# Loading the small per-column vectors as rows with an on-chip transpose, and splitting the 127-row weight loads into two transfers

A Trainium2 kernel in raw Bass, reviewed for correctness before it was run.

## The reference

~~~python
import numpy as np
import jax
import jax.numpy as jnp
def _softmax(x, axis=-1):
    return jax.nn.softmax(x, axis=axis)
def _gelu(x):
    return jax.nn.gelu(x, approximate=True)
def _silu(x):
    return jax.nn.silu(x)
def _sigmoid(x):
    return jax.nn.sigmoid(x)
def _layernorm(x, axis=-1, eps=1e-05):
    m = jnp.mean(x, axis=axis, keepdims=True)
    v = jnp.var(x, axis=axis, keepdims=True)
    return (x - m) / jnp.sqrt(v + eps)
def _scatter_add(tgt, idx, src, axis=0):
    return tgt.at[idx].add(src)
def _segment_sum(src, seg, n):
    return jax.ops.segment_sum(src, seg, n)
kernel_name = 'mk_recurrent_d1_jaxref_r4_863e00'
def setup_inputs(seed: int=0):
    np.random.seed(seed)
    _w = jnp.asarray
    def _L0_attn_setup():
        import jax, jax.numpy as jnp
        import numpy as np
        B, S, D, H, DH, FF = (4, 1024, 256, 16, 64, 1024)
        EPS = 1e-06
        def _layer_norm(x, g, b):
            m = jnp.mean(x, axis=-1, keepdims=True)
            v = jnp.mean(jnp.square(x - m), axis=-1, keepdims=True)
            return (x - m) * jax.lax.rsqrt(v + 1e-05) * g + b
        key = jax.random.key(seed)
        ks = jax.random.split(key, 8)
        s = 0.02
        return {'src': jax.random.normal(ks[0], (B, S, D), dtype=jnp.float32), 'Wq': jax.random.normal(ks[1], (D, H * DH), dtype=jnp.float32) * s, 'bq': jnp.zeros((H * DH,), jnp.float32), 'Wk': jax.random.normal(ks[2], (D, H * DH), dtype=jnp.float32) * s, 'bk': jnp.zeros((H * DH,), jnp.float32), 'Wv': jax.random.normal(ks[3], (D, H * DH), dtype=jnp.float32) * s, 'bv': jnp.zeros((H * DH,), jnp.float32), 'Wo': jax.random.normal(ks[4], (H * DH, D), dtype=jnp.float32) * s, 'bo': jnp.zeros((D,), jnp.float32), 'W1': jax.random.normal(ks[5], (D, FF), dtype=jnp.float32) * s, 'b1': jnp.zeros((FF,), jnp.float32), 'W2': jax.random.normal(ks[6], (FF, D), dtype=jnp.float32) * s, 'b2': jnp.zeros((D,), jnp.float32), 'g1': jnp.ones((D,), jnp.float32), 'be1': jnp.zeros((D,), jnp.float32), 'g2': jnp.ones((D,), jnp.float32), 'be2': jnp.zeros((D,), jnp.float32)}
    _L0_attn_in = _L0_attn_setup()
    def _L0_ffn_setup():
        import jax, jax.numpy as jnp
        import numpy as np
        BLOCK = 16
        _GRID = jnp.array([0.0, 0.5, 1.0, 1.5, 2.0, 3.0, 4.0, 6.0], dtype=jnp.float32)
        _MID = jnp.array([0.25, 0.75, 1.25, 1.75, 2.5, 3.5, 5.0], dtype=jnp.float32)
        def fp4_quant_dequant(x):
            shape = x.shape
            xb = x.reshape(shape[:-1] + (shape[-1] // BLOCK, BLOCK))
            scale = jnp.max(jnp.abs(xb), axis=-1, keepdims=True) / 6.0
            scale = jnp.maximum(scale, jnp.float32(1e-12))
            xn = xb / scale
            idx = jnp.searchsorted(_MID, jnp.abs(xn))
            q = _GRID[idx] * jnp.sign(xn) * scale
            return q.reshape(shape)
        def fp4_linear(x, w):
            xq = fp4_quant_dequant(x)
            wq = fp4_quant_dequant(w)
            return jnp.einsum('bsk,nk->bsn', xq, wq)
        key = jax.random.key(seed)
        k1, k2, k3, k4 = jax.random.split(key, 4)
        H, I = (256, 704)
        x = jax.random.normal(k1, (4, 1024, H), dtype=jnp.float32)
        w_gate = jax.random.normal(k2, (I, H), dtype=jnp.float32) * 0.02
        w_up = jax.random.normal(k3, (I, H), dtype=jnp.float32) * 0.02
        w_down = jax.random.normal(k4, (H, I), dtype=jnp.float32) * 0.02
        return {'x': x, 'w_gate': w_gate, 'w_up': w_up, 'w_down': w_down}
    _L0_ffn_in = _L0_ffn_setup()
    _d = {'L0_attn_src': _L0_attn_in['src'], 'L0_attn_Wq': _L0_attn_in['Wq'], 'L0_attn_bq': _L0_attn_in['bq'], 'L0_attn_Wk': _L0_attn_in['Wk'], 'L0_attn_bk': _L0_attn_in['bk'], 'L0_attn_Wv': _L0_attn_in['Wv'], 'L0_attn_bv': _L0_attn_in['bv'], 'L0_attn_Wo': _L0_attn_in['Wo'], 'L0_attn_bo': _L0_attn_in['bo'], 'L0_attn_W1': _L0_attn_in['W1'], 'L0_attn_b1': _L0_attn_in['b1'], 'L0_attn_W2': _L0_attn_in['W2'], 'L0_attn_b2': _L0_attn_in['b2'], 'L0_attn_g1': _L0_attn_in['g1'], 'L0_attn_be1': _L0_attn_in['be1'], 'L0_attn_g2': _L0_attn_in['g2'], 'L0_attn_be2': _L0_attn_in['be2'], 'L0_ffn_w_gate': _L0_ffn_in['w_gate'], 'L0_ffn_w_up': _L0_ffn_in['w_up'], 'L0_ffn_w_down': _L0_ffn_in['w_down']}
    _x0 = _d['L0_attn_src']
    _d['L0_attn_src'] = jax.random.normal(jax.random.fold_in(jax.random.key(seed), 1), (4, 2048, 256), dtype=_x0.dtype)
    del _x0
    return _d
def reference(L0_attn_src, L0_attn_Wq, L0_attn_bq, L0_attn_Wk, L0_attn_bk, L0_attn_Wv, L0_attn_bv, L0_attn_Wo, L0_attn_bo, L0_attn_W1, L0_attn_b1, L0_attn_W2, L0_attn_b2, L0_attn_g1, L0_attn_be1, L0_attn_g2, L0_attn_be2, L0_ffn_w_gate, L0_ffn_w_up, L0_ffn_w_down):
    def _L0_attn_ref(src, Wq, bq, Wk, bk, Wv, bv, Wo, bo, W1, b1, W2, b2, g1, be1, g2, be2):
        import jax, jax.numpy as jnp
        import numpy as np
        B, S, D, H, DH, FF = (4, 1024, 256, 16, 64, 1024)
        EPS = 1e-06
        def _layer_norm(x, g, b):
            m = jnp.mean(x, axis=-1, keepdims=True)
            v = jnp.mean(jnp.square(x - m), axis=-1, keepdims=True)
            return (x - m) * jax.lax.rsqrt(v + 1e-05) * g + b
        b, s = (src.shape[0], src.shape[1])
        q = (src @ Wq + bq).reshape(b, s, H, DH)
        k = (src @ Wk + bk).reshape(b, s, H, DH)
        v = (src @ Wv + bv).reshape(b, s, H, DH)
        Q = jax.nn.elu(q) + 1.0
        K = jax.nn.elu(k) + 1.0
        KV = jnp.einsum('bshd,bshm->bhdm', K, v)
        Z = 1.0 / (jnp.einsum('bshd,bhd->bsh', Q, K.sum(axis=1)) + EPS)
        o = jnp.einsum('bshd,bhdm,bsh->bshm', Q, KV, Z).reshape(b, s, H * DH)
        attn_out = o @ Wo + bo
        x = _layer_norm(src + attn_out, g1, be1)
        y = jax.nn.gelu(x @ W1 + b1, approximate=False) @ W2 + b2
        return _layer_norm(x + y, g2, be2)
    def _L0_ffn_ref(x, w_gate, w_up, w_down):
        import jax, jax.numpy as jnp
        import numpy as np
        BLOCK = 16
        _GRID = jnp.array([0.0, 0.5, 1.0, 1.5, 2.0, 3.0, 4.0, 6.0], dtype=jnp.float32)
        _MID = jnp.array([0.25, 0.75, 1.25, 1.75, 2.5, 3.5, 5.0], dtype=jnp.float32)
        def fp4_quant_dequant(x):
            shape = x.shape
            xb = x.reshape(shape[:-1] + (shape[-1] // BLOCK, BLOCK))
            scale = jnp.max(jnp.abs(xb), axis=-1, keepdims=True) / 6.0
            scale = jnp.maximum(scale, jnp.float32(1e-12))
            xn = xb / scale
            idx = jnp.searchsorted(_MID, jnp.abs(xn))
            q = _GRID[idx] * jnp.sign(xn) * scale
            return q.reshape(shape)
        def fp4_linear(x, w):
            xq = fp4_quant_dequant(x)
            wq = fp4_quant_dequant(w)
            return jnp.einsum('bsk,nk->bsn', xq, wq)
        gate = fp4_linear(x, w_gate)
        y = fp4_linear(x, w_up)
        h = jax.nn.silu(gate) * y
        return fp4_linear(h, w_down)
    x = L0_attn_src
    xn = _layernorm(x, axis=-1)
    s = _L0_attn_ref(xn, L0_attn_Wq, L0_attn_bq, L0_attn_Wk, L0_attn_bk, L0_attn_Wv, L0_attn_bv, L0_attn_Wo, L0_attn_bo, L0_attn_W1, L0_attn_b1, L0_attn_W2, L0_attn_b2, L0_attn_g1, L0_attn_be1, L0_attn_g2, L0_attn_be2)
    g = _silu(_L0_ffn_ref(xn, L0_ffn_w_gate, L0_ffn_w_up, L0_ffn_w_down))
    x = x + s * g
    return x
_drawn_inputs = setup_inputs
def setup_inputs(seed=0):
    import zlib
    import numpy as np
    out = dict(_drawn_inputs(seed))
    spreads = {'L0_attn_bq': (0.0, 0.8),
     'L0_attn_bk': (0.0, 0.8),
     'L0_attn_bv': (0.0, 0.8),
     'L0_attn_bo': (0.0, 0.8),
     'L0_attn_b1': (0.0, 0.8),
     'L0_attn_b2': (0.0, 0.8),
     'L0_attn_g1': (1.0, 0.6),
     'L0_attn_be1': (0.0, 0.8),
     'L0_attn_g2': (1.0, 0.6),
     'L0_attn_be2': (0.0, 0.8)}
    factors = {'L0_attn_Wq': 8.0,
     'L0_attn_Wk': 8.0,
     'L0_attn_Wv': 8.0,
     'L0_attn_Wo': 8.0,
     'L0_attn_W1': 8.0,
     'L0_attn_W2': 8.0,
     'L0_ffn_w_gate': 3.863,
     'L0_ffn_w_up': 3.755,
     'L0_ffn_w_down': 3.736}
    for name, (base, spread) in spreads.items():
        noise = np.random.default_rng([zlib.crc32(name.encode()), seed]).standard_normal(out[name].shape)
        drawn = base * np.exp(spread * noise) if base else spread * noise
        out[name] = jnp.asarray(drawn.astype(out[name].dtype))
    for name, factor in factors.items():
        out[name] = (out[name] * factor).astype(out[name].dtype)
    return out
~~~

## The kernel before

This version passed the check below.

Parts that the change does not touch are left out, as marked.

~~~python
import numpy as np
import concourse.bass as bass
from concourse import mybir
from contextlib import ExitStack
F32 = mybir.dt.float32
F32R = mybir.dt.float32r
ALU = mybir.AluOpType
ACT = mybir.ActivationFunctionType
AX = mybir.AxisListType
NT = 64
NG = NT // 4
D = 256
NB = 4
TB = 16
GRID_LO = float(2 ** 22 + 8)
GRID_MUL = float(2 ** 22)
SHRINK = 1.0 + 3.0 * 2.0 ** -24
LN_EPS = 1e-5
DEN_EPS = 1e-6
HALF = 352
CHUNKS = ((0, 4), (4, 8), (8, 11))
GU_PLACE = {(0, 1): 0, (0, 0): 1, (1, 0): 2, (3, 0): 3, (2, 0): 4, (3, 1): 5}
GQ_PLACE = {(1, 1): 0, (2, 1): 1}
SIGNALS = (
    "A_xT", "A_k", "A_G", "A_b1w", "A_bvwo", "A_wT", "A_ksm", "A_kv", "A_M",
    "A_wsh", "A_wTh", "A_xTh", "A_Kh", "A_xh", "A_e", "A_qc", "A_gt0", "A_mh",
    "cv", "A_one", "A_wk0", "A_b1c", "A_nm", "A_wsl", "A_wTl", "A_xTl", "A_K", "A_Kl1", "A_st", "A_xn", "A_qv", "A_qr", "A_bvm", "A_bvc",
    "A_ks", "A_gt1", "A_kvc", "A_Mc", "A_ml",
    "cp", "A_rs", "A_Kl0", "A_xl", "A_wk1", "A_wq", "A_wv", "A_qi", "A_qp",
    "xqT", "q", "guG", "guQ", "hT", "dw", "dn", "dt", "zt", "zs", "at", "f", "h", "x1T",
    "qr", "qe", "th", "hqc", "xqc", "xqTh", "hTh", "dc", "zc", "zh", "gth", "x1Th", "ge", "geh", "xn", "lnan", "lnbn",
    "hb0", "sel", "Q", "hu", "hh", "hmx", "hsc", "hrd", "xmx", "xsc", "xrd", "xqTl", "hTl", "zi", "zq", "zl", "gb",
    "x1Tl", "gel", "lna", "lnb", "fo",
    "hin", "hout", "xin", "xout", "lnap", "lnbp", "lnbs", "us", "xab", "xnb", "vb2",
    "wraw", "wk0", "wk1", "bk", "wgr", "wdr", "vec", "row", "wqr", "wv", "x0", "x1", "m0", "m1", "kst", "xs0", "xs1", "xtl", "mld", "out0", "out1",
)
# ... lines 37 to 42 left out
            self.e.wait_ge(sem, n)
def f(ap):
    return ap.bitcast(F32)
def bcast(v, n):
    return v.unsqueeze(0).broadcast_to([128, n])
def mm3(e, outp, lh, ll, rh, rl, start, stop, check=False):
    e.matmul(outp, lh, rh, start=start, stop=False, skip_group_check=check)
    e.matmul(outp, lh, rl, start=False, stop=False, skip_group_check=check)
    return e.matmul(outp, ll, rh, start=False, stop=stop, skip_group_check=check)
def gate_up_rows():
    rows = []
    for s in range(4):
        lo, r = (s // 2) * HALF, 0
        while r < HALF:
            at = s * HALF + r
            n = min(128 - at % 128, HALF - r)
            rows.append((at // 128, at % 128, n, s % 2, lo + r))
            r += n
    return rows
def build(nc, src, Wq, bq, Wk, bk, Wv, bv, Wo, bo, W1, b1, W2, b2, g1, be1, g2, be2,
# ... lines 63 to 65 left out
    m_dram = nc.dram_tensor("m_scratch", [NB, 2, 128, 8 * D], F32, kind="Internal").ap()
    xt_dram = nc.dram_tensor("xt_scratch", [NG, 2, 128, 1024], F32, kind="Internal").ap()
    ks_dram = nc.dram_tensor("ks_scratch", [NB, 128, 256], F32, kind="Internal").ap()
    ctx = ExitStack()
    with ctx:
        S = {n: ctx.enter_context(nc.semaphore("s_" + n)) for n in SIGNALS}
        def pb(name, cols):
            return ctx.enter_context(nc.psum_tensor(name, [128, cols], F32))
        QH, AC, GU = pb("QH", 1024), pb("AC", 1024), pb("GU", 1024)
        TT, DN = pb("TT", 512), pb("DN", 512)
        def sb(name, shape, dt=F32, scope=ctx):
            return scope.enter_context(nc.sbuf_tensor(name, shape, dt))
        wqh, wql = sb("wqh", [128, 2, 1024], F32R), sb("wql", [128, 2, 1024], F32R)
        w1h, w1l = sb("w1h", [128, 2, 1024], F32R), sb("w1l", [128, 2, 1024], F32R)
        w2h, w2l = sb("w2h", [128, 8, D], F32R), sb("w2l", [128, 8, D], F32R)
        wgh, wgl = sb("wgh", [128, 2, 1408], F32R), sb("wgl", [128, 2, 1408], F32R)
        wdh, wdl = sb("wdh", [128, 6, D], F32R), sb("wdl", [128, 6, D], F32R)
        vec = {n: sb("v_" + n, [128, D]) for n in ("bo", "g1", "be1", "b2", "g2", "be2")}
        b1c = sb("b1c", [128, 8])
        g1c, be1c = sb("g1c", [128, 2]), sb("be1c", [128, 2])
        ident = sb("ident", [128, 128])
        neg1 = sb("neg1", [128, 1])
        nhalf = sb("nhalf", [128, 4])
        mv = sb("mv", [128, NT, 2])
        rstd, nmr = sb("rstd", [128, NT]), sb("nmr", [128, NT])
        A = ExitStack()
        wkh, wkl = sb("wkh", [128, 2, 1024], F32R, A), sb("wkl", [128, 2, 1024], F32R, A)
        Ex = sb("ex", [128, 1024], F32, A)
        wv_s, wo_s = sb("wv_s", [128, 2, 1024], F32, A), sb("wo_s", [128, 8, D], F32, A)
        bvwo = sb("bvwo", [128, 8, D], F32, A)
        bvc = sb("bvc", [128, 8], F32, A)
        R = ExitStack()
        raw = sb("raw", [128, 2816], F32, R)
        R.close()
        sb("rawpad", [128, 1408], F32, A)
        m32_even = sb("m320", [128, 2, D], F32, A)
        sb("rawrest", [128, 896], F32, A)
        m32 = [m32_even, sb("m321", [128, 2, D], F32, A)]
        K_alt = sb("kah", [128, 1024], F32R, A), sb("kal", [128, 1024], F32R, A)
        gt = sb("gt", [128, 2, 1024], F32, A)
# ... lines 106 to 109 left out
        X = [sb(f"xa{i}", [128, 4, D], F32, A) for i in range(2)]
        U = [sb(f"u{i}", [128, 1024], F32, A) for i in range(2)]
# ... lines 112 to 125 left out
        XN = sb("XN", [128, 4, D])
        xa, HC = sb("xa", [128, 512]), sb("hc", [128, 704])
        XC = sb("xc", [128, 512])
# ... lines 129 to 134 left out
        EG = [sb(f"eg{i}", [128, 512]) for i in range(2)]
# ... lines 136 to 138 left out
        HB = [sb(f"hb{i}", [128, 736]) for i in range(3)]
# ... lines 140 to 146 left out
        RH = [sb(f"rh{i}", [128, 512], F32R) for i in range(4)]
        RL = [sb(f"rl{i}", [128, 512], F32R) for i in range(4)]
# ... lines 149 to 182 left out
        W_LATER = {1: (Wq, wqh, wql, 2), 2: (W1, w1h, w1l, 2), 3: (W2, w2h, w2l, 8)}
        WSL = (4, 6, 8, 10)
        WSH = (4, 5, 7, 8)
# ... lines 186 to 223 left out
        HU_ORDER = ((0, 1), (0, 0), (1, 0), (1, 1), (2, 1), (3, 0), (2, 0), (3, 1))
# ... lines 225 to 228 left out
        def _(e):
            w = Waits(e)
            def load_x(g):
                if g >= 2:
                    w.wait_ge(S["A_xn"], 4 * (g - 2) + 4)
                    w.wait_ge(S["A_xT"], 2 * (g - 2) + 2)
                    w.wait_ge(S["A_xh"], 4 * (g - 2) + 4)
                    w.wait_ge(S["A_xl"], 4 * (g - 2) + 4)
                e.dma_start(X[g % 2][:], src_t[g]).then_inc(S[f"x{g % 2}"], 16)
            load_x(0)
            wk_src = Wk.rearrange("(t p) n -> p t n", p=128)
            wk_dst = raw2.rearrange("p (t n) -> p t n", t=2)
            for half in range(2):
                c = half * 512
                e.dma_start(wk_row[:, c:c + 512], bcast(Wk[D - 1, c:c + 512], 512)).then_inc(S[f"wk{half}"], 16)
                e.dma_start(wk_dst[:, 0, c:c + 512], wk_src[:, 0, c:c + 512]).then_inc(S[f"wk{half}"], 16)
                e.dma_start(wk_dst[0:127, 1, c:c + 512], wk_src[0:127, 1, c:c + 512]).then_inc(S[f"wk{half}"], 16)
                if half == 0:
                    e.dma_start(wk_dst[127:128, 1, :], bk.unsqueeze(0)).then_inc(S["bk"], 16)
            load_x(1)
            for i in range(NT + 2):
                if i in load_at:
                    n = load_at[i]
                    wt, _, _, t = W_LATER[n]
                    w.wait_ge(S["A_wsh"], WSH[n - 1])
                    w.wait_ge(S["A_wsl"], WSL[n - 1])
                    if n == 3:
                        w.wait_ge(S["A_b1w"], 1)
                    if n == 1:
                        w.wait_ge(S["A_wk0"], 2)
                        w.wait_ge(S["A_wk1"], 2)
                        wq_src, wq_dst = wt.rearrange("(t p) n -> p t n", p=128), raw2.rearrange("p (t n) -> p t n", t=2)
                        e.dma_start(wq_row, bcast(wt[D - 1], 1024)).then_inc(S["wqr"], 16)
                        e.dma_start(wq_dst[:, 0, :], wq_src[:, 0, :]).then_inc(S["wqr"], 16)
                        e.dma_start(wq_dst[0:127, 1, :], wq_src[0:127, 1, :]).then_inc(S["wqr"], 16)
                        e.dma_start(wq_dst[127:128, 1, :], bq.unsqueeze(0)).then_inc(S["wqr"], 16)
                    else:
                        e.dma_start(raw2.rearrange("p (t n) -> p t n", t=t),
                                    wt.rearrange("(t p) n -> p t n", p=128)).then_inc(S["wraw"], 16)
                if i == 0:
                    e.dma_start(g1c[:], g1.rearrange("(t p) -> p t", p=128), allow_slow_non_contiguous=True).then_inc(S["vec"], 16)
                    e.dma_start(be1c[:], be1.rearrange("(t p) -> p t", p=128), allow_slow_non_contiguous=True).then_inc(S["vec"], 16)
                    e.dma_start(b1c[:], b1.rearrange("(j p) -> p j", p=128), allow_slow_non_contiguous=True).then_inc(S["vec"], 16)
                    e.dma_start(bvc[:], bv.rearrange("(j p) -> p j", p=128), allow_slow_non_contiguous=True).then_inc(S["vec"], 16)
                if i == 2:
                    e.dma_start(wv_row, bcast(Wv[D - 1], 1024)).then_inc(S["wv"], 16)
                    e.dma_start(wv_s[:], Wv.rearrange("(t p) n -> p t n", p=128)).then_inc(S["wv"], 16)
                    e.dma_start(wo_s[:], Wo.rearrange("(j p) n -> p j n", p=128)).then_inc(S["wv"], 16)
                if i == 34:
                    for n, v in (("bo", bo), ("g1", g1), ("be1", be1), ("b2", b2), ("g2", g2), ("be2", be2)):
                        e.dma_start(vec[n][:], bcast(v, D)).then_inc(S["row"], 16)
                if i == 8:
                    w.wait_ge(S["A_wsh"], WSH[3])
                    w.wait_ge(S["A_wsl"], WSL[3])
                    for t, p, n, up, r in gate_up_rows():
                        e.dma_start(rw3[p:p + n, t, :], (wg, wu)[up][r:r + n, :]).then_inc(S["wgr"], 16)
                if i == 17:
                    w.wait_ge(S["A_wT"], 4)
                    e.dma_start(rd3, wd.rearrange("(t p) k -> p t k", p=128)).then_inc(S["wdr"], 16)
                if i % 4 == 0 and 1 <= i // 4 and i // 4 + 1 < NG:
                    load_x(i // 4 + 1)
                if i % 2 == 1 and i < NT:
                    pr = i // 2
                    w.wait_ge(S["A_xTh"], pr + 1)
                    w.wait_ge(S["A_xTl"], pr + 1)
                    for part, v in enumerate((xth, xtl)):
                        e.dma_start(xt_dram[pr // 2, part, :, (pr % 2) * 512:(pr % 2 + 1) * 512],
# ... lines 296 to 300 left out
                if 8 <= i % TB <= 11 and i > TB:
# ... lines 302 to 304 left out
                    for part in range(2):
                        e.dma_start(m_dram[b, part, :, r * 512:(r + 1) * 512],
                                    f(m_buf(b, r)[part])).then_inc(S[f"m{r % 2}"], 16)
            w.wait_ge(S["A_k"], 2 * NT)
            w.wait_ge(S["A_K"], 2 * NT)
            e.dma_start(Xb[0][:], src_t[0]).then_inc(S["x0"], 16)
# ... lines 311 to 354 left out
        def _(e):
            w = Waits(e)
            def turn_x(pr):
# ... lines 358 to 361 left out
                w.wait_ge(S["A_xTh"], pr)
                w.wait_ge(S["A_xTl"], pr)
                for kt in range(2):
                    for t in range(2):
                        last = e.transpose(TT[:, kt * 256 + t * 128:kt * 256 + (t + 1) * 128],
                                           X[g % 2][:, t0 + t, kt * 128:(kt + 1) * 128], ident[:])
                last.then_inc(S["A_xT"], 1)
            def k_half(i, half):
                pr, o = i // 2, (i % 2) * 128
                h, l = xth[pr % 2], xtl[pr % 2]
                c = half * 512
                w.wait_ge(S["A_xTh"], pr + 1)
                w.wait_ge(S["A_xTl"], pr + 1)
                w.wait_ge(S["A_wsh"], 2 * half + 2)
                w.wait_ge(S["A_wsl"], 2 * half + 2)
                w.wait_ge(S["A_K"], 2 * (i - 1) + half + 1)
                for kt in range(2):
                    last = mm3(e, QH[:, c:c + 512], h[:, kt, o:o + 128], l[:, kt, o:o + 128],
                               wkh[:, kt, c:c + 512], wkl[:, kt, c:c + 512], kt == 0, kt == 1)
                last.then_inc(S["A_k"], 1)
            def g_half(i, half):
                first, last_t = i % TB == 0, i % TB == TB - 1
# ... lines 384 to 388 left out
                    w.wait_ge(S["A_gt0"], i // TB)
                    w.wait_ge(S["A_gt1"], i // TB)
                w.wait_ge(S["A_Kh"], 2 * i + half + 1)
                w.wait_ge(S["A_Kl1" if half else "A_Kl0"], i + 1)
                for kt, bank in ((0, AC), (1, GU)):
                    last = mm3(e, bank[:, c:c + 512], xnh[i % 2][:, kt * 128:(kt + 1) * 128],
                               xnl[i % 2][:, kt * 128:(kt + 1) * 128], kh[:, c:c + 512], kl[:, c:c + 512],
                               first, last_t)
                last.then_inc(S["A_G"], 1)
            def be1_w1():
                w.wait_ge(S["wraw"], 16)
                w.wait_ge(S["vec"], 64)
                for j in range(8):
                    for kt in range(2):
                        last = e.matmul(DN[:, j:j + 1], raw2[:, kt * 1024 + j * 128:kt * 1024 + (j + 1) * 128], be1c[:, kt:kt + 1],
                                        start=kt == 0, stop=kt == 1)
                last.then_inc(S["A_b1w"], 1)
            def bv_wo(r):
                w.wait_ge(S["A_bvm"], 3)
                w.wait_ge(S["wv"], 48)
                w.wait_ge(S["A_b1c"], 1)
                w.wait_ge(S["A_bvc"], r)
                for j in (2 * r, 2 * r + 1):
                    last = e.matmul(DN[:, (j % 2) * D:(j % 2 + 1) * D], kvt[:, j, :], wo_s[:, j, :], start=True, stop=True)
                last.then_inc(S["A_bvwo"], 1)
            def turn_w(n):
                tiles, rows, _, _ = weight_turn(n)
                w.wait_ge(S["A_qp"], ((n // 2) if n < 6 else 3) + 1)
                w.wait_ge(S["A_bvc"], 4)
                w.wait_ge(S["A_wTh"], n)
                w.wait_ge(S["A_wTl"], n)
                if n >= 4:
                    w.wait_ge(S["A_Mc"], 8)
                for i, t in enumerate(tiles):
                    last = e.transpose(DN[0:rows, i * 128:(i + 1) * 128], t, ident[:])
                last.then_inc(S["A_wT"], 1)
            def k_sums(b):
                w.wait_ge(S["A_gt1"], b + 1)
                w.wait_ge(S["cp"], 2)
                w.wait_ge(S["A_wTh"], 12 if b else 4)
                w.wait_ge(S["A_wTl"], 12 if b else 4)
                w.wait_ge(S["A_Mc"], 8 * b)
                for j in range(8):
                    last = e.matmul(DN[:, 2 * j:2 * j + 2], gt[:, 1, j * 128:(j + 1) * 128], ident[:, 126:128], start=True, stop=True)
                last.then_inc(S["A_ksm"], 1)
            def kv_map(b, hf):
                bank = map_bank(b, hf)
# ... lines 436 to 439 left out
                if bank is TT:
                    w.wait_ge(S["A_xTh"], NT // 2)
                    w.wait_ge(S["A_xTl"], NT // 2)
                elif hf:
                    w.wait_ge(S["A_kvc"], 4 * b + 2)
                for j in range(4 * hf, 4 * hf + 4):
                    for kt in range(2):
                        last = e.matmul(bank[:, (j % 4) * 128:(j % 4 + 1) * 128], wv_s[:, kt, j * 128:(j + 1) * 128],
                                        gt[:, kt, j * 128:(j + 1) * 128], start=(kt == 0), stop=(kt == 1))
                last.then_inc(S["A_kv"], 1)
            def m_map(b, r):
                bank = map_bank(b, r)
                w.wait_ge(S["A_kvc"], 4 * b + 4)
                if b == NB - 1 and r >= 2:
                    w.wait_ge(S["A_Mc"], 8 * b + 2 * r - 2)
                elif b < NB - 1 and r:
                    w.wait_ge(S["A_Mc"], 8 * b + 2 * r)
                for j in (2 * r, 2 * r + 1):
                    last = e.matmul(bank[:, (j % 2) * D:(j % 2 + 1) * D], kvt[:, j, :], wo_s[:, j, :], start=True, stop=True)
                last.then_inc(S["A_M"], 1)
            def extra_pe(i):
                b, r = i // TB - 1, i % TB
                if i == 5:
                    be1_w1()
                if i in small_pe:
                    bv_wo(small_pe[i])
                if i in turn_at:
                    turn_w(turn_at[i])
                if b >= 0 and r == 2:
                    k_sums(b)
                if b >= 0 and r in (3, 4):
                    kv_map(b, r - 3)
# ... lines 472 to 749 left out
            down(NT - 1)
        @block.scalar
        def _(e):
            w = Waits(e)
            def split_w(n):
                _, hi, _, t = W_LATER[n]
                src_w = raw2.rearrange("p (t n) -> p t n", t=t)
                if n == 1:
                    w.wait_ge(S["A_wq"], 2)
                    w.wait_ge(S["wqr"], 64)
                else:
                    w.wait_ge(S["wraw"], 16 * (n - 1))
                if n == 2:
                    w.wait_ge(S["vec"], 64)
                    for kt in range(2):
                        e.activation(hi[:, kt, :], src_w[:, kt, :], ACT.Identity, scale=g1c[:, kt:kt + 1]).then_inc(S["A_wsh"], 1)
                else:
                    e.activation(hi[:], src_w, ACT.Copy).then_inc(S["A_wsh"], 1)
            def ln_apply(i):
                g = i // 4
                x = X[g % 2][:, i % 4, 0:D - 1]
                w.wait_ge(S["A_rs"], g + 1)
                w.wait_ge(S["A_nm"], g + 1)
                w.wait_ge(S["A_st"], 9 * g + 8)
                e.activation(x, x, ACT.Identity, bias=nmr[:, i:i + 1], scale=rstd[:, i:i + 1]).then_inc(S["A_xn"], 1)
            def wk_hi(half):
                c, rt = half * 512, raw2.rearrange("p (t n) -> p t n", t=2)
                w.wait_ge(S[f"A_wk{half}"], 2)
                w.wait_ge(S["bk"], 16)
                w.wait_ge(S["cp"], 2)
                e.activation(wkh[:, 0, c:c + 512], rt[:, 0, c:c + 512], ACT.Copy).then_inc(S["A_wsh"], 1)
                e.activation(wkh[:, 1, c:c + 512], rt[:, 1, c:c + 512], ACT.Identity, bias=ident[:, 127:128]).then_inc(S["A_wsh"], 1)
            def x_hi(i):
                w.wait_ge(S["A_xn"], i + 1)
                w.wait_ge(S["A_one"], i // 4 + 1)
                if i >= 2:
                    w.wait_ge(S["A_G"], 2 * (i - 2) + 2)
                e.activation(xnh[i % 2][:], X[(i // 4) % 2][:, i % 4, :], ACT.Copy).then_inc(S["A_xh"], 1)
            def k_hi(i, half):
                c = half * 512
                w.wait_ge(S["A_K"], 2 * i + half + 1)
                if i >= 2:
                    w.wait_ge(S["A_G"], 2 * (i - 2) + half + 1)
                e.activation(k_buf(i)[0][:, c:c + 512], U[i % 2][:, c:c + 512], ACT.Copy).then_inc(S["A_Kh"], 1)
            def k_exp(i, half):
                c = half * 512
                w.wait_ge(S["A_k"], 2 * i + half + 1)
                w.wait_ge(S["cv"], 2)
                w.wait_ge(S["A_K"], 2 * (i - 1) + half + 1)
                e.activation(Ex[:, c:c + 512], QH[:, c:c + 512], ACT.Exp, bias=neg1[:, 0:1]).then_inc(S["A_e"], 1)
            def quant_abs(k):
# ... lines 801 to 900 left out
            extra_act(NT + 1)
            extra_act(NT + 2)
            for r in range(4):
                m_hi(NB - 1, r)
            end_of_a(w)
            def q_bank(j):
                return QH[:, (j % 2) * 512:(j % 2 + 1) * 512]
            def q_exp(g, j):
                w.wait_ge(S["q"], 8 * g + j + 1)
                w.wait_ge(S["vec"], 64)
                if j >= 2:
                    w.wait_ge(S["Q"], 8 * g + j - 1)
                else:
                    w.wait_ge(S["dt"], g)
                e.activation(EG[j % 2][:], q_bank(j), ACT.Relu).then_inc(S["qr"], 1)
                w.wait_ge(S["qr"], 8 * g + j + 1)
                e.activation(q_bank(j), q_bank(j), ACT.Exp).then_inc(S["qe"], 1)
            def ring_hi(j, src, sem):
                e.activation(RH[j % 4][:], src, ACT.Copy).then_inc(S[sem], 1)
            def z_hi(g, j):
                w.wait_ge(S["zq"], 8 * g + j + 1)
                if j >= 4:
                    w.wait_ge(S["at"], 8 * g + j - 3)
                else:
                    w.wait_ge(S["f"], 8 * (g - 1) + j + 5)
                ring_hi(j, q_bank(j), "zh")
            def gelu(g, j):
                w.wait_ge(S["h"], 8 * g + j + 1)
                w.wait_ge(S["vec"], 64)
                w.wait_ge(S["A_b1c"], 1)
                e.activation(q_bank(j), q_bank(j), ACT.Gelu, bias=b1c[:, j:j + 1]).then_inc(S["ge"], 1)
            def gelu_hi(g, j):
                w.wait_ge(S["ge"], 8 * g + j + 1)
                if j >= 4:
                    w.wait_ge(S["f"], 8 * g + j - 3)
                else:
                    w.wait_ge(S["at"], 8 * g + j + 5)
                ring_hi(j, q_bank(j), "geh")
# ... lines 939 to 942 left out
            def x_norm(g, t):
                i = 4 * g + t
                w.wait_ge(*bx_done(g))
                w.wait_ge(S["A_nm"], g + 1)
                w.wait_ge(S["A_rs"], g + 1)
                if g:
# ... lines 949 to 1102 left out
                g_tanh(d)
        @block.vector
        def _(e):
            w = Waits(e)
            def split_w(n, m0, m1, t):
                _, hi, lo, _ = W_LATER[n]
                rt = raw2.rearrange("p (t n) -> p t n", t=t)
                if n == 1:
                    w.wait_ge(S["A_wq"], 2)
                    w.wait_ge(S["wqr"], 64)
                else:
                    w.wait_ge(S["wraw"], 16 * (n - 1))
                w.wait_ge(S["A_wsh"], WSH[n])
                if n == 2:
                    e.scalar_tensor_tensor(lo[:, m0, :], rt[:, m0, :], g1c[:, m0:m1], f(hi[:, m0, :]),
                                           ALU.mult, ALU.subtract).then_inc(S["A_wsl"], 1)
                else:
                    e.tensor_tensor(lo[:, m0:m1, :], rt[:, m0:m1, :], f(hi[:, m0:m1, :]), ALU.subtract).then_inc(S["A_wsl"], 1)
            def ln_pair(g, p):
                x = X[g % 2]
                w.wait_ge(*((S["x0"], 16 * (g // 2 + 1)) if g % 2 == 0 else (S["x1"], 16 * (g // 2 + 1))))
                w.wait_ge(S["A_st"], 9 * g)
                for t in (2 * p, 2 * p + 1):
                    e.bn_stats(bst[:, t, :], x[:, t, :]).then_inc(S["A_st"], 1)
            def ln_aggr(g):
                for t in range(4):
                    w.wait_ge(S["A_st"], 9 * g + t + 1)
                    e.bn_aggr(mv[:, 4 * g + t, :], bst[:, t, :]).then_inc(S["A_st"], 1)
                w.wait_ge(S["A_st"], 9 * g + 8)
                w.wait_ge(S["A_rs"], g)
                e.tensor_scalar(vtm[:], mv[:, 4 * g:4 * g + 4, 1], LN_EPS, None, ALU.add).then_inc(S["A_st"], 1)
            def ln_shift(g):
                w.wait_ge(S["A_rs"], g + 1)
                e.scalar_tensor_tensor(nmr[:, 4 * g:4 * g + 4], mv[:, 4 * g:4 * g + 4, 0], -1.0, rstd[:, 4 * g:4 * g + 4],
                                       ALU.mult, ALU.mult).then_inc(S["A_nm"], 1)
            def ones_col(g):
                w.wait_ge(S["A_st"], 9 * g + 8)
                e.memset(X[g % 2][:, :, D - 1:D], 1.0).then_inc(S["A_one"], 1)
            def xT_lo(pr):
                w.wait_ge(S["A_xT"], pr + 1)
                w.wait_ge(S["A_xTh"], pr + 1)
                if pr >= 2:
                    w.wait_ge(S["A_k"], 2 * (2 * pr - 2))
                    w.wait_ge(S[f"xs{pr % 2}"], 32 * (pr // 2))
                e.tensor_tensor(xtl[pr % 2][:], pair(TT[:]), f(xth[pr % 2][:]), ALU.subtract).then_inc(S["A_xTl"], 1)
            def k_lo(i):
                w.wait_ge(S["A_K"], 2 * i + 2)
# ... lines 1150 to 1215 left out
            def g_out(b):
                w.wait_ge(S["A_G"], 2 * TB * (b + 1))
                w.wait_ge(S["A_qr"], 8 if b else 6)
                if b:
                    w.wait_ge(S["A_kv"], 2 * b)
                e.tensor_copy(gt[:, 1, :], GU[:]).then_inc(S["A_gt1"], 1)
                if b == 0:
                    w.wait_ge(S["A_bvwo"], 4)
                    e.memset(kvt[:], 0.0).then_inc(S["A_bvm"], 1)
            def kv_out(b, hf):
                bank = map_bank(b, hf)
                w.wait_ge(S["A_bvm"], 4)
                w.wait_ge(S["A_M"], 4 * b)
                w.wait_ge(S["A_kv"], 2 * b + hf + 1)
                for p in (0, 64):
                    e.tensor_copy(kvt[p:p + 64, 4 * hf:4 * hf + 4, p:p + 64],
                                  bank[p:p + 64, :].rearrange("q (j d) -> q j d", j=4)[:, :, p:p + 64]).then_inc(S["A_kvc"], 1)
            def m_out(b, r):
                bank, k = map_bank(b, r), 4 * b + r
                w.wait_ge(S["A_M"], k + 1)
                w.wait_ge(S["A_bvc"], 4)
                w.wait_ge(S["A_wT"], 4)
                w.wait_ge(S["A_mh"], k - 1)
                w.wait_ge(S["A_ml"], k - 1)
                w.wait_ge(S["A_ks"], 5 * b + 1)
                for j in (2 * r, 2 * r + 1):
                    e.scalar_tensor_tensor(m32[r % 2][:, j % 2, :], bvwo[:, j, :], ksum[:, j:j + 1],
                                           bank[:, (j % 2) * D:(j % 2 + 1) * D], ALU.mult, ALU.add).then_inc(S["A_Mc"], 1)
            def m_lo(b, r):
                k, mo = 4 * b + r, m_buf(b, r)
                w.wait_ge(S["A_Mc"], 2 * k + 2)
                w.wait_ge(S["A_mh"], k + 1)
                e.tensor_tensor(mo[1], m32[r % 2][:].rearrange("p n d -> p (n d)"), f(mo[0]), ALU.subtract).then_inc(S["A_ml"], 1)
            e.memset(neg1[:], -1.0).then_inc(S["cv"], 1)
            e.memset(ksA[:], 0.0).then_inc(S["cv"], 1)
            def wk_less(half):
                c, rt = half * 512, raw2.rearrange("p (t n) -> p t n", t=2)
                w.wait_ge(S[f"wk{half}"], 48)
                for t, rows in ((0, 128), (1, 127)):
                    e.tensor_tensor(rt[0:rows, t, c:c + 512], rt[0:rows, t, c:c + 512], wk_row[0:rows, c:c + 512],
                                    ALU.subtract).then_inc(S[f"A_wk{half}"], 1)
            def wk_lo(half):
                c, rt = half * 512, raw2.rearrange("p (t n) -> p t n", t=2)
                w.wait_ge(S[f"A_wk{half}"], 2)
                w.wait_ge(S["bk"], 16)
                w.wait_ge(S["cp"], 2)
                w.wait_ge(S["A_wsh"], 2 * half + 1)
                e.tensor_tensor(wkl[:, 0, c:c + 512], rt[:, 0, c:c + 512], f(wkh[:, 0, c:c + 512]), ALU.subtract).then_inc(S["A_wsl"], 1)
                w.wait_ge(S["A_wsh"], 2 * half + 2)
                e.scalar_tensor_tensor(wkl[:, 1, c:c + 512], rt[:, 1, c:c + 512], ident[:, 127:128], f(wkh[:, 1, c:c + 512]),
                                       ALU.add, ALU.subtract).then_inc(S["A_wsl"], 1)
            def extra_dve(i):
                b, r = i // TB - 1, i % TB
                if i in t_at:
                    quant_round(t_at[i])
                if i - 1 in split_at:
                    n = split_at[i - 1]
                    m = W_LATER[n][3] // 2
                    split_w(n, 0, m, 2 * m)
                    split_w(n, m, 2 * m, 2 * m)
                if i == 6:
                    w.wait_ge(S["A_b1w"], 1)
                    e.tensor_tensor(b1c[:], b1c[:], DN[:, 0:8], ALU.add).then_inc(S["A_b1c"], 1)
                if i == 5:
                    e.memset(kvt[:], 0.0).then_inc(S["A_bvm"], 1)
                    w.wait_ge(S["A_bvm"], 1)
                    w.wait_ge(S["vec"], 64)
                    for p in (0, 64):
                        e.tensor_copy(kvt[p:p + 64, :, p:p + 64],
                                      bvc[p:p + 64, :].unsqueeze(2).broadcast_to([64, 8, 64])).then_inc(S["A_bvm"], 1)
                if i - 1 in small_pe:
                    bvwo_out(small_pe[i - 1])
                if i - 1 in turn_at:
                    wT_lo(turn_at[i - 1])
                if b >= 0 and r == 2:
                    g_out(b)
# ... lines 1292 to 1633 left out
        def _(e):
            w = Waits(e)
            def rstd_of(g):
                w.wait_ge(S["A_st"], 9 * g + 9)
                w.wait_ge(S["cp"], 3)
                e.tensor_tensor(rstd[:, 4 * g:4 * g + 4], vtm[:], nhalf[:], ALU.pow).then_inc(S["A_rs"], 1)
            def x_lo(i):
                w.wait_ge(S["A_xh"], i + 1)
                w.wait_ge(S["A_one"], i // 4 + 1)
                w.wait_ge(S["A_xn"], i + 1)
                if i >= 2:
                    w.wait_ge(S["A_G"], 2 * (i - 2) + 2)
                e.tensor_tensor(xnl[i % 2][:], X[(i // 4) % 2][:, i % 4, :], f(xnh[i % 2][:]), ALU.subtract).then_inc(S["A_xl"], 1)
            def k_lo(i):
                w.wait_ge(S["A_K"], 2 * i + 1)
                w.wait_ge(S["A_Kh"], 2 * i + 1)
                if i >= 2:
                    w.wait_ge(S["A_G"], 2 * (i - 2) + 1)
                kh, kl = k_buf(i)
                e.tensor_tensor(kl[:, 0:512], U[i % 2][:, 0:512], f(kh[:, 0:512]), ALU.subtract).then_inc(S["A_Kl0"], 1)
            def quant_in(k):
                a, _, nb = quant_w(k)
                w.wait_ge(S["A_qv"], 8 * k + 8)
                e.tensor_tensor(blocks(a), blocks(a), spread(rs_w[k % 3][:, 0:nb], nb), ALU.mult).then_inc(S["A_qi"], 1)
            def quant_out(k):
                a, _, nb = quant_w(k)
                w.wait_ge(S["A_qr"], 2 * k + 2)
                e.tensor_tensor(blocks(a), blocks(a), spread(sn_w[k % 3][:, 0:nb], nb), ALU.mult).then_inc(S["A_qp"], 1)
            e.memset(ident[:], 0.0).then_inc(S["cp"], 1)
            w.wait_ge(S["cp"], 1)
            e.affine_select(out=ident[:], in_=ident[:], compare_op=ALU.not_equal, fill=1.0, base=0,
                            pattern=[[-1, 128]], channel_multiplier=1).then_inc(S["cp"], 1)
            e.memset(nhalf[:], -0.5).then_inc(S["cp"], 1)
            def wk_less(half):
                c, rt = half * 512, raw2.rearrange("p (t n) -> p t n", t=2)
                w.wait_ge(S[f"wk{half}"], 48)
                for t, rows in ((0, 128), (1, 127)):
                    e.tensor_tensor(rt[0:rows, t, c:c + 512], rt[0:rows, t, c:c + 512], wk_row[0:rows, c:c + 512],
                                    ALU.subtract).then_inc(S[f"A_wk{half}"], 1)
            def wq_less(t):
                rows = 127 if t else 128
                wq_raw = raw2[0:rows, t * 1024:(t + 1) * 1024]
                w.wait_ge(S["wqr"], 64)
                e.tensor_tensor(wq_raw, wq_raw, wq_row[0:rows, :], ALU.subtract).then_inc(S["A_wq"], 1)
            def wv_less(t):
                w.wait_ge(S["wv"], 48)
                e.tensor_tensor(wv_s[:, t, :], wv_s[:, t, :], wv_row, ALU.subtract).then_inc(S["A_wv"], 1)
            def extra_pool(i):
                if i in (0, 1):
                    wq_less(i)
                if i in (4, 5):
                    wv_less(i - 4)
# ... lines 1686 to 1806 left out
_INS = ["src", "Wq", "bq", "Wk", "bk", "Wv", "bv", "Wo", "bo", "W1", "b1", "W2", "b2", "g1", "be1", "g2", "be2"]
_FFN = ["w_gate", "w_up", "w_down"]
def kernel(**inputs):
# ... lines 1810 to 1815 left out
    for name in ["L0_attn_" + n for n in _INS] + ["L0_ffn_" + n for n in _FFN]:
        a = _np.ascontiguousarray(inputs[name])
        arrays[f"in_{name}"] = a
        args.append(nc.dram_tensor(f"in_{name}", a.shape, _mybir.dt.from_np(a.dtype), kind="ExternalInput").ap())
    out = nc.dram_tensor("out_0", (4, 2048, 256), _mybir.dt.float32, kind="ExternalOutput").ap()
# ... lines 1821 to 1824 left out
~~~

## The change

The four vectors g1, be1, b1 and bv were read from DRAM with element-sized strided transfers. They now arrive as contiguous 128-element rows in one [20, 128] buffer, TensorE transposes that buffer once into PSUM, and VectorE copies the result into a shared `cols` tile whose slices replace the four old tiles. The 127-row loads of Wk and Wq are each cut into 112 and 15 rows so that most of the data spreads over 16 DMA engines instead of one. Semaphore targets are raised to match, and consumers of the vectors wait on the copy rather than on the DMA.

~~~diff
--- before.py
+++ after.py
@@ -21,11 +21,11 @@
 CHUNKS = ((0, 4), (4, 8), (8, 11))
 GU_PLACE = {(0, 1): 0, (0, 0): 1, (1, 0): 2, (3, 0): 3, (2, 0): 4, (3, 1): 5}
 GQ_PLACE = {(1, 1): 0, (2, 1): 1}
 SIGNALS = (
-    "A_xT", "A_k", "A_G", "A_b1w", "A_bvwo", "A_wT", "A_ksm", "A_kv", "A_M",
+    "A_vT", "A_xT", "A_k", "A_G", "A_b1w", "A_bvwo", "A_wT", "A_ksm", "A_kv", "A_M",
     "A_wsh", "A_wTh", "A_xTh", "A_Kh", "A_xh", "A_e", "A_qc", "A_gt0", "A_mh",
-    "cv", "A_one", "A_wk0", "A_b1c", "A_nm", "A_wsl", "A_wTl", "A_xTl", "A_K", "A_Kl1", "A_st", "A_xn", "A_qv", "A_qr", "A_bvm", "A_bvc",
+    "cv", "A_one", "A_wk0", "A_vc", "A_b1c", "A_nm", "A_wsl", "A_wTl", "A_xTl", "A_K", "A_Kl1", "A_st", "A_xn", "A_qv", "A_qr", "A_bvm", "A_bvc",
     "A_ks", "A_gt1", "A_kvc", "A_Mc", "A_ml",
     "cp", "A_rs", "A_Kl0", "A_xl", "A_wk1", "A_wq", "A_wv", "A_qi", "A_qp",
     "xqT", "q", "guG", "guQ", "hT", "dw", "dn", "dt", "zt", "zs", "at", "f", "h", "x1T",
     "qr", "qe", "th", "hqc", "xqc", "xqTh", "hTh", "dc", "zc", "zh", "gth", "x1Th", "ge", "geh", "xn", "lnan", "lnbn",
@@ -48,8 +48,10 @@
 def mm3(e, outp, lh, ll, rh, rl, start, stop, check=False):
     e.matmul(outp, lh, rh, start=start, stop=False, skip_group_check=check)
     e.matmul(outp, lh, rl, start=False, stop=False, skip_group_check=check)
     return e.matmul(outp, ll, rh, start=False, stop=stop, skip_group_check=check)
+def rows_of_16(n):
+    return ((0, n - n % 16), (n - n % 16, n)) if n % 16 else ((0, n),)
 def gate_up_rows():
     rows = []
     for s in range(4):
         lo, r = (s // 2) * HALF, 0
@@ -80,10 +82,10 @@
         w2h, w2l = sb("w2h", [128, 8, D], F32R), sb("w2l", [128, 8, D], F32R)
         wgh, wgl = sb("wgh", [128, 2, 1408], F32R), sb("wgl", [128, 2, 1408], F32R)
         wdh, wdl = sb("wdh", [128, 6, D], F32R), sb("wdl", [128, 6, D], F32R)
         vec = {n: sb("v_" + n, [128, D]) for n in ("bo", "g1", "be1", "b2", "g2", "be2")}
-        b1c = sb("b1c", [128, 8])
-        g1c, be1c = sb("g1c", [128, 2]), sb("be1c", [128, 2])
+        cols = sb("cols", [128, 20])
+        g1c, be1c, b1c, bvc = cols[:, 0:2], cols[:, 2:4], cols[:, 4:12], cols[:, 12:20]
         ident = sb("ident", [128, 128])
         neg1 = sb("neg1", [128, 1])
         nhalf = sb("nhalf", [128, 4])
         mv = sb("mv", [128, NT, 2])
@@ -92,9 +94,9 @@
         wkh, wkl = sb("wkh", [128, 2, 1024], F32R, A), sb("wkl", [128, 2, 1024], F32R, A)
         Ex = sb("ex", [128, 1024], F32, A)
         wv_s, wo_s = sb("wv_s", [128, 2, 1024], F32, A), sb("wo_s", [128, 8, D], F32, A)
         bvwo = sb("bvwo", [128, 8, D], F32, A)
-        bvc = sb("bvc", [128, 8], F32, A)
+        vrows = sb("vrows", [20, 128], F32, A)
         R = ExitStack()
         raw = sb("raw", [128, 2816], F32, R)
         R.close()
         sb("rawpad", [128, 1408], F32, A)
@@ -241,9 +243,10 @@
             for half in range(2):
                 c = half * 512
                 e.dma_start(wk_row[:, c:c + 512], bcast(Wk[D - 1, c:c + 512], 512)).then_inc(S[f"wk{half}"], 16)
                 e.dma_start(wk_dst[:, 0, c:c + 512], wk_src[:, 0, c:c + 512]).then_inc(S[f"wk{half}"], 16)
-                e.dma_start(wk_dst[0:127, 1, c:c + 512], wk_src[0:127, 1, c:c + 512]).then_inc(S[f"wk{half}"], 16)
+                for p0, p1 in rows_of_16(127):
+                    e.dma_start(wk_dst[p0:p1, 1, c:c + 512], wk_src[p0:p1, 1, c:c + 512]).then_inc(S[f"wk{half}"], 16)
                 if half == 0:
                     e.dma_start(wk_dst[127:128, 1, :], bk.unsqueeze(0)).then_inc(S["bk"], 16)
             load_x(1)
             for i in range(NT + 2):
@@ -259,18 +262,17 @@
                         w.wait_ge(S["A_wk1"], 2)
                         wq_src, wq_dst = wt.rearrange("(t p) n -> p t n", p=128), raw2.rearrange("p (t n) -> p t n", t=2)
                         e.dma_start(wq_row, bcast(wt[D - 1], 1024)).then_inc(S["wqr"], 16)
                         e.dma_start(wq_dst[:, 0, :], wq_src[:, 0, :]).then_inc(S["wqr"], 16)
-                        e.dma_start(wq_dst[0:127, 1, :], wq_src[0:127, 1, :]).then_inc(S["wqr"], 16)
+                        for p0, p1 in rows_of_16(127):
+                            e.dma_start(wq_dst[p0:p1, 1, :], wq_src[p0:p1, 1, :]).then_inc(S["wqr"], 16)
                         e.dma_start(wq_dst[127:128, 1, :], bq.unsqueeze(0)).then_inc(S["wqr"], 16)
                     else:
                         e.dma_start(raw2.rearrange("p (t n) -> p t n", t=t),
                                     wt.rearrange("(t p) n -> p t n", p=128)).then_inc(S["wraw"], 16)
                 if i == 0:
-                    e.dma_start(g1c[:], g1.rearrange("(t p) -> p t", p=128), allow_slow_non_contiguous=True).then_inc(S["vec"], 16)
-                    e.dma_start(be1c[:], be1.rearrange("(t p) -> p t", p=128), allow_slow_non_contiguous=True).then_inc(S["vec"], 16)
-                    e.dma_start(b1c[:], b1.rearrange("(j p) -> p j", p=128), allow_slow_non_contiguous=True).then_inc(S["vec"], 16)
-                    e.dma_start(bvc[:], bv.rearrange("(j p) -> p j", p=128), allow_slow_non_contiguous=True).then_inc(S["vec"], 16)
+                    for v, r, n in ((g1, 0, 2), (be1, 2, 2), (b1, 4, 8), (bv, 12, 8)):
+                        e.dma_start(vrows[r:r + n, :], v.rearrange("(t p) -> t p", p=128)).then_inc(S["vec"], 16)
                 if i == 2:
                     e.dma_start(wv_row, bcast(Wv[D - 1], 1024)).then_inc(S["wv"], 16)
                     e.dma_start(wv_s[:], Wv.rearrange("(t p) n -> p t n", p=128)).then_inc(S["wv"], 16)
                     e.dma_start(wo_s[:], Wo.rearrange("(j p) n -> p j n", p=128)).then_inc(S["wv"], 16)
@@ -394,11 +396,15 @@
                     last = mm3(e, bank[:, c:c + 512], xnh[i % 2][:, kt * 128:(kt + 1) * 128],
                                xnl[i % 2][:, kt * 128:(kt + 1) * 128], kh[:, c:c + 512], kl[:, c:c + 512],
                                first, last_t)
                 last.then_inc(S["A_G"], 1)
+            def turn_cols():
+                w.wait_ge(S["vec"], 64)
+                w.wait_ge(S["cp"], 2)
+                e.transpose(DN[:, 0:20], vrows[:], ident[0:20, 0:20]).then_inc(S["A_vT"], 1)
             def be1_w1():
                 w.wait_ge(S["wraw"], 16)
-                w.wait_ge(S["vec"], 64)
+                w.wait_ge(S["A_vc"], 1)
                 for j in range(8):
                     for kt in range(2):
                         last = e.matmul(DN[:, j:j + 1], raw2[:, kt * 1024 + j * 128:kt * 1024 + (j + 1) * 128], be1c[:, kt:kt + 1],
                                         start=kt == 0, stop=kt == 1)
@@ -458,8 +464,10 @@
                     last = e.matmul(bank[:, (j % 2) * D:(j % 2 + 1) * D], kvt[:, j, :], wo_s[:, j, :], start=True, stop=True)
                 last.then_inc(S["A_M"], 1)
             def extra_pe(i):
                 b, r = i // TB - 1, i % TB
+                if i == 2:
+                    turn_cols()
                 if i == 5:
                     be1_w1()
                 if i in small_pe:
                     bv_wo(small_pe[i])
@@ -755,13 +763,13 @@
                 _, hi, _, t = W_LATER[n]
                 src_w = raw2.rearrange("p (t n) -> p t n", t=t)
                 if n == 1:
                     w.wait_ge(S["A_wq"], 2)
-                    w.wait_ge(S["wqr"], 64)
+                    w.wait_ge(S["wqr"], 80)
                 else:
                     w.wait_ge(S["wraw"], 16 * (n - 1))
                 if n == 2:
-                    w.wait_ge(S["vec"], 64)
+                    w.wait_ge(S["A_vc"], 1)
                     for kt in range(2):
                         e.activation(hi[:, kt, :], src_w[:, kt, :], ACT.Identity, scale=g1c[:, kt:kt + 1]).then_inc(S["A_wsh"], 1)
                 else:
                     e.activation(hi[:], src_w, ACT.Copy).then_inc(S["A_wsh"], 1)
@@ -906,9 +914,8 @@
             def q_bank(j):
                 return QH[:, (j % 2) * 512:(j % 2 + 1) * 512]
             def q_exp(g, j):
                 w.wait_ge(S["q"], 8 * g + j + 1)
-                w.wait_ge(S["vec"], 64)
                 if j >= 2:
                     w.wait_ge(S["Q"], 8 * g + j - 1)
                 else:
                     w.wait_ge(S["dt"], g)
@@ -925,9 +932,8 @@
                     w.wait_ge(S["f"], 8 * (g - 1) + j + 5)
                 ring_hi(j, q_bank(j), "zh")
             def gelu(g, j):
                 w.wait_ge(S["h"], 8 * g + j + 1)
-                w.wait_ge(S["vec"], 64)
                 w.wait_ge(S["A_b1c"], 1)
                 e.activation(q_bank(j), q_bank(j), ACT.Gelu, bias=b1c[:, j:j + 1]).then_inc(S["ge"], 1)
             def gelu_hi(g, j):
                 w.wait_ge(S["ge"], 8 * g + j + 1)
@@ -1108,9 +1114,9 @@
                 _, hi, lo, _ = W_LATER[n]
                 rt = raw2.rearrange("p (t n) -> p t n", t=t)
                 if n == 1:
                     w.wait_ge(S["A_wq"], 2)
-                    w.wait_ge(S["wqr"], 64)
+                    w.wait_ge(S["wqr"], 80)
                 else:
                     w.wait_ge(S["wraw"], 16 * (n - 1))
                 w.wait_ge(S["A_wsh"], WSH[n])
                 if n == 2:
@@ -1249,9 +1255,9 @@
             e.memset(neg1[:], -1.0).then_inc(S["cv"], 1)
             e.memset(ksA[:], 0.0).then_inc(S["cv"], 1)
             def wk_less(half):
                 c, rt = half * 512, raw2.rearrange("p (t n) -> p t n", t=2)
-                w.wait_ge(S[f"wk{half}"], 48)
+                w.wait_ge(S[f"wk{half}"], 64)
                 for t, rows in ((0, 128), (1, 127)):
                     e.tensor_tensor(rt[0:rows, t, c:c + 512], rt[0:rows, t, c:c + 512], wk_row[0:rows, c:c + 512],
                                     ALU.subtract).then_inc(S[f"A_wk{half}"], 1)
             def wk_lo(half):
@@ -1272,15 +1278,18 @@
                     n = split_at[i - 1]
                     m = W_LATER[n][3] // 2
                     split_w(n, 0, m, 2 * m)
                     split_w(n, m, 2 * m, 2 * m)
+                if i == 3:
+                    w.wait_ge(S["A_vT"], 1)
+                    e.tensor_copy(cols[:], DN[:, 0:20]).then_inc(S["A_vc"], 1)
                 if i == 6:
                     w.wait_ge(S["A_b1w"], 1)
-                    e.tensor_tensor(b1c[:], b1c[:], DN[:, 0:8], ALU.add).then_inc(S["A_b1c"], 1)
+                    e.tensor_tensor(b1c, b1c, DN[:, 0:8], ALU.add).then_inc(S["A_b1c"], 1)
                 if i == 5:
                     e.memset(kvt[:], 0.0).then_inc(S["A_bvm"], 1)
                     w.wait_ge(S["A_bvm"], 1)
-                    w.wait_ge(S["vec"], 64)
+                    w.wait_ge(S["A_vc"], 1)
                     for p in (0, 64):
                         e.tensor_copy(kvt[p:p + 64, :, p:p + 64],
                                       bvc[p:p + 64, :].unsqueeze(2).broadcast_to([64, 8, 64])).then_inc(S["A_bvm"], 1)
                 if i - 1 in small_pe:
@@ -1665,16 +1674,16 @@
                             pattern=[[-1, 128]], channel_multiplier=1).then_inc(S["cp"], 1)
             e.memset(nhalf[:], -0.5).then_inc(S["cp"], 1)
             def wk_less(half):
                 c, rt = half * 512, raw2.rearrange("p (t n) -> p t n", t=2)
-                w.wait_ge(S[f"wk{half}"], 48)
+                w.wait_ge(S[f"wk{half}"], 64)
                 for t, rows in ((0, 128), (1, 127)):
                     e.tensor_tensor(rt[0:rows, t, c:c + 512], rt[0:rows, t, c:c + 512], wk_row[0:rows, c:c + 512],
                                     ALU.subtract).then_inc(S[f"A_wk{half}"], 1)
             def wq_less(t):
                 rows = 127 if t else 128
                 wq_raw = raw2[0:rows, t * 1024:(t + 1) * 1024]
-                w.wait_ge(S["wqr"], 64)
+                w.wait_ge(S["wqr"], 80)
                 e.tensor_tensor(wq_raw, wq_raw, wq_row[0:rows, :], ALU.subtract).then_inc(S["A_wq"], 1)
             def wv_less(t):
                 w.wait_ge(S["wv"], 48)
                 e.tensor_tensor(wv_s[:, t, :], wv_s[:, t, :], wv_row, ALU.subtract).then_inc(S["A_wv"], 1)
~~~

## The check

The check is the build for the chip, then a run in the instruction-level simulator with its race detector on. The run must end, and the outputs must be finite and agree with the reference within bounds. The ways it can end:

A. it passes
B. a data race: two accesses to the same memory (SBUF, PSUM or DRAM) that nothing orders, a PSUM bank conflict among them
C. a semaphore race: a wait that different increments can meet, or an increment or clear that is not ordered with a wait and can change what the wait sees
D. deadlock or hang: instructions wait on each other for ever, whether the build finds the cycle, the simulator stops, or the run times out
E. NaN or inf turns up in an output or on the way
F. wrong values: finite, but they differ from the reference by more than the check allows
G. a read of memory that was never written or still holds another tile's data, or an access out of bounds
H. the build refuses the kernel: no space, an operand or instruction that the hardware rules do not allow, or a check of the builder such as low-precision accumulation
I. the chip stops the program with an error

## The review, before the run

**DMA counts.**
- `rows_of_16(127)` gives (0,112) and (112,127). Each `wk{half}` therefore receives broadcast + tile 0 + two parts, 4 × 16 = 64. Both `wk_less` bodies (VectorE and GpSimd) now wait for 64.
- `wqr` receives broadcast + tile 0 + two parts + bq, 5 × 16 = 80. `wq_less` and both `split_w` bodies wait for 80.
- `vec` still receives 4 × 16 = 64, and `turn_cols` waits for all of it.
- No visible wait is left at a partial total that several transfers could meet.
- Rows 112:127 and the bias row 127:128 do not overlap.

**Layout.** g1 fills rows 0–1, be1 2–3, b1 4–11 and bv 12–19, so all 20 rows of `vrows` are written. After the transpose, column r+t on partition p holds `v[t*128+p]`, which is the old "(t p) -> p t" layout. The slices 0:2, 2:4, 4:12 and 12:20 match.

**Transpose operands.** The input is [20,128], the identity is `ident[0:20, 0:20]` and the output is [128,20]. This agrees with out = in.T @ identity as the Trainium skill's "TensorE: Matmul & The Clock Gate" states it. All operands are fp32. `cp` ≥ 2 covers the memset and `affine_select` that build `ident`.

**PSUM bank DN.**
- The transpose is the first visible use of the bank, at `i == 2`.
- VectorE reads it after `A_vT` and signals `A_vc`. `be1_w1` overwrites columns 0:8 only after `w.wait_ge(S["A_vc"], 1)`.
- `bv_wo` still waits for `A_b1c`, and `turn_w` for `A_bvc`. Write, read and next write are ordered, with no collision.
- Each `be1_w1` pair opens with `start=kt == 0`, so the transpose leaves nothing to accumulate onto.

**Readers of `cols`.**
- PE reads `be1c` after `A_vc`. ACT reads `g1c` after `A_vc`.
- VectorE's own `split_w(2)` waits for `A_wsh`, which ACT raises only after `A_vc`.
- `bvc` at `i == 5` waits for `A_vc`.
- The in-place `b1c` add waits for `A_b1w`, which follows `A_vc` on PE. `gelu` keeps its `A_b1c` wait.
- ACT reads columns 0:2 and VectorE writes 4:12. These bytes are disjoint, as already happens with columns of `rstd`.
- Dropping `vec` from `q_exp` is safe because it reads none of these vectors.

**Deadlock.**
- The `vec` transfers are issued at sync `i == 0`. They sit behind at most the Wq load, whose waits concern the Wk splits. PE's `k_half(0, 1)` needs `A_wsh` and `A_wsl` at 4 anyway, so nothing depends on PE reaching trip 2.
- VectorE waits at trip 3 for PE's trip 2. The existing pairs use the same one-trip skew: `be1_w1` at 5 and its consumer at 6, `small_pe` with `i - 1`.
- ACT's `split_w(2)` needs W1, which needs VectorE's `split_w(1)`. Waiting on VectorE trip 3 closes no visible cycle.

**Buffer reuse.** The phase-A buffer `vrows` is later overlaid by phase-B tiles. PE waited for its DMA and read it at trip 2, so any wait on a late PE signal orders the reuse.

Growing this slot from 32 to 512 bytes moves `raw` and everything after it by 480 bytes against phase B. The one visible early phase-B write, `Xb[0]`, waits for `A_k` and `A_K`. Those waits fit an overlay of `wkh`, `wkl` and `Ex`, which lie before `vrows` and do not move relative to phase B. Other phase-B accesses appear to follow `end_of_a`, whose body is not shown.

**SBUF space: least trusted.** Phase A grows by 480 bytes per partition and phase B not at all. The shown permanent tiles come to about 22,900 floats and the shown phase-A tiles to about 22,900 more, before the hidden ones. The Trainium skill's "SBUF — State Buffer" page leaves about 208 KiB usable, or 53,248 floats. The `rawpad`/`m320` overlay suggests the author was short of room. The remainder cannot be computed from the visible lines, but 120 floats is small.

**Semaphores and numerics.** The signal list grows from 133 to 135, under the 256 on the core, of which some are reserved. The arithmetic on the values is unchanged.

Chances: A 77%, B 6%, C 2%, D 4%, E 1%, F 2%, G 2%, H 5%, I 1%.

Forecast: A

## The result

The version passed the check. It also gave the right result on a Trainium2 chip.

## Which parts matter

Each of these was run through the same check:

- the change without its part at lines 269 to 462 (from `e.dma_start(g1c[:], g1.rearrange("(t p) -> p t", p=128), allow_slow_no`) of the kernel before: deadlocked ("DeadlockException: Deadlock detected! / simulate(): machine quiescent with 18 timeline(s) still parked — deadlock: /   core 0 I-12878: parked on SemWait { wait: SyncWait { sync_type: semaphore, id: 128, ant_name: Some("s_A_K"), wait_mode: sem_ge_imm, wait_value: Some(7), wait_reg: None }, receive_overhead_ns: 4 }")
- the change without its part at lines 1276 to 1676 (from `if i == 6:`) of the kernel before: failed with a semaphore race ("SemaphoreRace: Pool (I-23546) waits for semaphore $216 s_wk1 >= 48, which can be met by SP (I-58) (incremented it to 16), SP (I-59) (incremented it to 32), SP (I-60) (incremented it to 48) and also by SP (I-59) (incremented it to 32), SP (I-60) (incremented it to 48), SP (I-61) (incremented it to 64): on hardware the wait may pass after either.")

## Why

**Weight-load counts.** `rows_of_16(127)` returns (0,112) and (112,127), so one 127-row load becomes two.
- `wk{half}` now receives broadcast + tile 0 + two parts, 4 × 16 = 64.
- `wqr` receives five transfers, 80.
- The waits moved with them: both `wk_less` bodies to 64, and `wq_less` and both `split_w` bodies to 80.

A stale target is the easy slip to make in such a change, and one run with a part left out shows it. With the part from line 1276 to 1676 removed, GpSimd's `wk_less` is back at 48. The tool reports "Pool (I-23546) waits for semaphore $216 s_wk1 >= 48", a value that I-58, I-59 and I-60 can meet, and equally I-59, I-60 and I-61. The wait could then pass with one of the four transfers still outstanding, so the subtraction could read rows or the broadcast before they had landed.

That part also drops the VectorE copy at `i == 3`, and with it the only increment of `A_vc`. The race was reported first, so this run says nothing about the copy. A stale 64 on `wqr` alone was not run.

**The chain from DMA to `cols`.** There are four links:
- `turn_cols` waits for `vec` at 64, the full total of the four row loads, and for `cp` at 2, so `ident` is complete.
- The transpose raises `A_vT`.
- VectorE waits `w.wait_ge(S["A_vT"], 1)`, copies, and raises `A_vc`.
- `be1_w1`, ACT's `split_w(2)` and the `kvt` fill wait for `A_vc`.

In the first run with a part left out (lines 269 to 462), the old column loads and the old `vec` wait in `be1_w1` return, and `turn_cols` disappears with its call. In code order, VectorE reaches the `A_vT` wait in `extra_dve(3)`. The only increment stood in `turn_cols`, called from `extra_pe(2)`, and it no longer exists.

The printed line shows an engine parked on `s_A_K` at 7. In the visible code that value fits `k_half(4, 0)`, `k_exp(4, 0)`, `k_hi(3, 0)` or GpSimd's `k_lo(3)`. The line does not say which. It is one of 18 parked timelines, and the lines that raise `A_K` are left out. That VectorE's missing `A_vT` is the root follows from the code, not from the message.

**PSUM bank DN.** The transpose writes `DN[:, 0:20]`, and `be1_w1` later writes columns 0:8 of the same bank. Its new wait on `A_vc` puts VectorE's read before that write. Had `be1_w1` kept only its `wraw` and `vec` waits, the order of the copy and the matmuls would have rested on other chains, such as W1's load waiting for VectorE's `split_w(1)`, whose trips the shown lines do not give. Without such an order `be1c` could be read before it was written (not run). Each matmul pair in `be1_w1` opens with `start=kt == 0`, so no transposed data is accumulated.

**Layout.** The rows land at 0, 2, 4 and 12, with counts 2, 2, 8 and 8. The slices `cols[:, 0:2]`, `2:4`, `4:12` and `12:20` match, and all 20 rows are written before the transpose reads them. A wrong offset could have given finite wrong numbers, or a read of rows never written (not run).

**Space and reuse.** The `vrows` slot is 480 bytes per partition larger than the old `bvc`. The build accepted it, and the race detector found no clash with the later tiles.

**Not settled.** No run removes the split loads alone or the `A_vc` waits alone. No timing is shown, so the gain from fewer tiny descriptors and wider spraying is unmeasured here.

## On a chip

The version also gave the right result on a Trainium2 chip. That run does not show every order in which DMAs can complete: the Trainium skill's "DMA: Bandwidth & Descriptors" page says each transfer's engines finish independently and only the full count means the data has landed, which the 64 and 80 targets respect. Whether the change is faster is shown by nothing above.

## The review in hindsight

The forecast was right. Two steps decided it. The first was counting each DMA semaphore afresh (64 for `wk{half}`, 80 for `wqr`) and checking every visible waiter on each engine, including the second copy of `wk_less` on GpSimd. The run with that part left out failed on exactly that GpSimd wait.

The second was following `A_vT` and `A_vc` through DN. The review placed VectorE's trip 3 behind PE's trip 2 and found no cycle. The deadlock with the PE part removed agrees with that dependency.

The review put its least trust in SBUF space, which it could not compute from the visible lines. The build settled that the tiles fit, so this doubt was honest rather than a flaw. No real flaw shows in the other steps.

## What to carry to other kernels

When one DMA is split into several on the same semaphore, recompute the total and raise every wait on it, on every engine that holds a copy of the consumer. A target left at the old total can be met by different subsets of transfers, and here the detector reported a semaphore race. When data moves from a direct load to a chain through another engine, check that each new wait has its increment in the same change, and that the next writer of the PSUM bank waits for the copy out of it.
